# A change to a kernel

A Trainium2 kernel in raw Bass. Each change is traced through the code before it is run; then its result is given, and at the end why.

## The inputs

From the reference program:

~~~python
kernel_name = 'mk_gnn_resnorm_d4_gnn_r8_548fa7'
~~~

The reference program's inputs, by name, type and shape:

~~~text
x: float32 [6250, 128]
src: int32 [106250]
dst: int32 [106250]
edge_type_4: int32 [106250]
L0_gnn_W_proj: float32 [128, 128]
L0_gnn_a_src: float32 [1, 4, 32]
L0_gnn_a_tgt: float32 [1, 4, 32]
L0_gnn_bias: float32 [128]
L1_gnn_W_msg: float32 [128, 128]
L1_gnn_W_self: float32 [128, 128]
L1_gnn_b_self: float32 [128]
L1_gnn_gamma: float32 [128]
L1_gnn_beta: float32 [128]
L2_gnn_w_i: float32 [128]
L2_gnn_w_j: float32 [128]
L3_gnn_weight: float32 [5, 128, 128]
L3_gnn_bias: float32 [5, 128]
~~~

## The kernel

This version passes the check below. Parts that the changes do not touch are left out, as marked.

~~~python
import numpy as np
from contextlib import ExitStack
import concourse.bass as bass
from concourse import mybir
FP = mybir.dt.float32
BF = mybir.dt.bfloat16
I32 = mybir.dt.int32
ALU = mybir.AluOpType
ACT = mybir.ActivationFunctionType
AXX = mybir.AxisListType.X
RMAX = bass.bass_isa.ReduceOp.max
ds = bass.ds
P = 128
N = 6250
E = 106250
D = 128
H = 4
DH = D // H
R = 4
NB = -(-N // P)
NP = NB * P
LAST = N - (NB - 1) * P
U = 8
RING = 4
K = -(-E // (P * U * RING)) * U * RING
GROUPS = K // U
LAPS = K // (U * RING)
AHEAD = U * RING
TG = -(-K // P)
KP = TG * P
W = 32
WIDE = NP + W
# ... lines 33 to 35 left out
TINY = 1e-37
SPREAD = 60.0
NODE_TURNS = 7
LN_EPS = 1e-5
SLOPE0, SLOPE2 = 0.2, 0.01
HALF = 4 * P
class Chain:
    def __init__(self, eng, sem, start=0):
        self.eng, self.sem, self.start, self.n = eng, sem, start, 0
    def step(self, ins):
        self.n += 1
        ins.then_inc(self.sem, 1)
        self.eng.wait_ge(self.sem, self.start + self.n)
def per(ap, n):
    return ap.unsqueeze(len(ap.shape)).to_broadcast([*ap.shape, n])
def times(ap, n):
    return ap.unsqueeze(1).to_broadcast([ap.shape[0], n, *ap.shape[1:]])
def build(nc, x, xT, src, dst, etype, w_proj, a_src, a_tgt, bias0, w_msgT, w_selfT, b_self,
# ... lines 54 to 56 left out
    with ctx:
        def sb(name, shape, dt=FP):
            return ctx.enter_context(nc.sbuf_tensor(name, shape, dt))
        def sem(name):
            return nc.alloc_semaphore(name=name)
        def dram(name, shape, dt=FP):
            return nc.dram_tensor(name, shape, dt, kind="Internal").ap()
        DSTP = dram("dst_padded", (KP * P + 1,), I32)
        SRCP = dram("src_padded", (KP * P,), I32)
# ... lines 66 to 71 stand in the diff
        V2 = dram("table2v", (NP, 2))
        T2 = dram("table2", (NP, D + 2))
        T3 = dram("table3", (R * NP, D))
        IDX3D = dram("index3", (P, KP), I32)
        RUNS = dram("running_max", ((K + U) * P, D))
        XBUF = sb("XBUF", [P, WIDE])
        X = XBUF[:, 0:NP].rearrange("p (b f) -> p b f", f=D)
        DEN = XBUF[0:1 + H, :]
        ACC = sb("ACC", [P, WIDE])
        BUF = sb("BUF", [P, H * WIDE])
        TB = BUF[:, :].rearrange("p (h n) -> p h n", h=H)
        HS = BUF[:, 0:NP].rearrange("p (b f) -> p b f", f=D)
        UB = BUF[:, WIDE:2 * WIDE]
        AGG = BUF[:, 2 * WIDE:2 * WIDE + NP].rearrange("p (b f) -> p b f", f=D)
        OLO = BUF[:, 3 * WIDE:3 * WIDE + U * P].rearrange("p (u n) -> p u n", u=U)
        IDX3 = BUF[:, 4 * WIDE - KP:4 * WIDE].bitcast(I32)
        LO = BUF[:, 2 * WIDE:2 * WIDE + KP]
        HI = BUF[:, 2 * WIDE + KP:2 * WIDE + 2 * KP]
        REL0 = sb("REL0", [P, KP])
        REL = sb("REL", [P, KP])
        PEN = sb("PEN", [P, KP])
        SRC = sb("SRC", [P, KP], I32)
        BASE0 = sb("BASE0", [1, KP])
        BASE = sb("BASE", [1, KP], I32)
        SHIFT = sb("SHIFT", [P, 1])
        FLAG = sb("FLAG", [P, 4], I32)
        IOTA = sb("IOTA", [P, P])
        IDENT = sb("IDENT", [P, P])
# ... lines 100 to 104 left out
        SC = sb("SC", [P, 16])
# ... lines 106 to 112 left out
        RDEN = sb("RDEN", [P, NB])
        VC = sb("VC", [P, NB, 2])
        ONE = sb("ONE", [P, P])
        ZERO = sb("ZERO", [P, U * W])
        G = sb("G", [P, RING, U, D + H])
        IC = sb("IC", [P, RING * U], I32)
        SEL = sb("SEL", [P, 2, U, W])
        PROD = sb("PROD", [P, U * H, W])
        Z = sb("Z", [P, U, H])
        ZL = sb("ZL", [P, 2, U, H])
        ZMAX = sb("ZMAX", [P, U, H])
        WE = sb("WE", [P, 2, U, 1 + H])
        GW = sb("GW", [P, 2, U, D])
        GF = G[:].rearrange("p r u f -> p (r u f)")
        SA, SX, YS, SD = (GF[:, i * 2 * HALF:(i + 1) * 2 * HALF].rearrange("p (q n) -> p q n", q=2) for i in range(4))
        SD = SD[0:1 + H]
# ... lines 129 to 131 left out
        WB = PROD[:].rearrange("p u n -> p (u n)")
        ST = sb("ST", [P, NB, 2 * H])
        BN6 = sb("BN6", [P, 2, 4, 6])
        SM = sb("SM", [P, 2, 4, 8])
        PS = [ctx.enter_context(nc.psum_tensor(f"PS{i}", [P, 512], FP)) for i in range(8)]
# ... lines 137 to 140 left out
        def pass_wait(eng):
            eng.sem_inc(passed, 1)
        def half(turn, b):
            return turn * 2 + b, 4 - b, turn * 7 + 4 * b, turn * 7 * P + HALF * b
        def passes(eng):
            return eng.value_load(FLAG[0:1, 0:1], min_val=1, max_val=NP // W + 1)
        def tiles_of(eng, turn, b):
            return eng.snap(turn * (U * RING) + b * U, min_val=0, max_val=K - U)
        def edge_lists():
            tiles = lambda i: BUF[:, i * KP:(i + 1) * KP].rearrange("p (g e) -> p g e", e=P)
            Fd, Fp, Fs, Ft, F1 = (tiles(i) for i in range(5))
            Rd, Rp, Rs, Rt = (BUF[:, i * KP:(i + 1) * KP].bitcast(I32).rearrange("p (g e) -> p g e", e=P)
# ... lines 153 to 158 stand in the diff
            far, zero = (BUF[0:1, 11 * KP + i * NPAD:11 * KP + i * NPAD + NPAD // 2].bitcast(I32) for i in range(2))
            neg = sb("neg", [1, 1], I32)
            pads, padded, rows_in = sem("pads"), sem("padded"), sem("rows_in")
            iotas, red_in, red_out = sem("iotas"), sem("red_in"), sem("red_out")
# ... lines 163 to 168 stand in the diff
                def _(sp):
                    for to, of in ((DSTP[1:1 + E], dst), (SRCP[0:E], src), (TYPP[0:E], etype)):
                        sp.dma_start(to.rearrange("(a b) -> a b", b=850),
                                     of.rearrange("(a b) -> a b", b=850)).then_inc(padded, 16)
                    sp.wait_ge(pads, 1)
                    sp.dma_start(DSTP[0:1].unsqueeze(0), neg[:]).then_inc(padded, 16)
                    for h in range(2):
                        for to, of in ((DSTP[1 + E:], far), (SRCP[E:], zero), (TYPP[E:], zero)):
                            sp.dma_start(to[h * (NPAD // 2):(h + 1) * (NPAD // 2)].unsqueeze(0), of).then_inc(padded, 16)
                    sp.wait_ge(padded, 10 * 16)
                    lay = lambda y: y.rearrange("(g p e) -> p g e", p=P, e=P)
                    for to, of in ((Rd, DSTP[1:]), (Rp, DSTP[0:KP * P]), (Rs, SRCP), (Rt, TYPP)):
                        sp.dma_start(to, lay(of)).then_inc(rows_in, 16)
                    sp.wait_ge(base_ready, 1)
# ... lines 183 to 194 stand in the diff
                    g.memset(neg[:], -1)
                    g.memset(zero, 0)
                    g.drain().then_inc(pads, 1)
                    g.iota(IOTA[:], [[1, P]], base=0, channel_multiplier=0,
                           allow_small_or_imprecise_dtypes=True)
                    g.iota(ipart, [[1, 1]], base=0, channel_multiplier=1,
                           allow_small_or_imprecise_dtypes=True)
                    g.drain().then_inc(iotas, 1)
                    pool.wait_ge(red_in, 1)
                    g.partition_all_reduce(SC[:, 4:6], SC[:, 2:4], P, RMAX).then_inc(red_out, 1)
                @block.vector
                def _(dve):
                    ch = Chain(dve, chain)
                    v.memset(EPS[:], LN_EPS)
                    v.memset(ONE[:], 1.0)
                    v.memset(BASE[:], 0)
                    dve.wait_ge(iotas, 1)
                    v.tensor_scalar(IDENT[:], IOTA[:], ipart, None, ALU.is_equal).then_inc(ident_ready, 1)
                    dve.wait_ge(rows_in, 64)
                    v.tensor_copy(Fd, Rd)
# ... lines 215 to 220 stand in the diff
                    ch.step(v.scalar_tensor_tensor(F1, Fd, float(N), Fd, ALU.is_lt, ALU.mult))
                    ch.step(v.tensor_tensor(F1, F1, per(bmin[:], P), ALU.subtract))
                    ch.step(v.tensor_reduce(SC[:, 2:3], flat(F1), AXX, ALU.max))
                    ch.step(v.tensor_tensor(F1, Fp, Fd, ALU.subtract))
                    ch.step(v.tensor_reduce(SC[:, 3:4], flat(F1), AXX, ALU.max))
                    dve.sem_inc(red_in, 1)
                    ch.step(v.tensor_tensor(F1, Fp, Fd, ALU.not_equal))
                    v.tensor_tensor(Fd, Fd, per(bmin[:], P), ALU.subtract)
                    ch.step(v.scalar_tensor_tensor(Ft, Ft, float(NP), Fs, ALU.mult, ALU.add))
# ... lines 230 to 233 left out
                    for n, to in enumerate((REL0, SRC, idx3)):
                        for h, (g0, g1) in enumerate(((0, 4), (4, TG))):
                            dve.wait_ge(turned, 2 * n + h + 1)
                            ins = v.tensor_copy(to[:, g0 * P:g1 * P], PS[2 * n + h][:, 0:(g1 - g0) * P])
# ... lines 238 to 247 left out
                def _(pe):
                    pe.wait_ge(ident_ready, 1)
                    pe.wait_ge(rows_ready, 1)
                    for n, lst in enumerate((Fd, Fs, Ft)):
                        for h, (g0, g1) in enumerate(((0, 4), (4, TG))):
                            for i in range(g0, g1):
                                last = t.transpose(PS[2 * n + h][:, (i - g0) * P:(i - g0 + 1) * P],
                                                   lst[:, i, :], IDENT[:])
                            last.then_inc(turned, 1)
        def table0():
            x_in, w_in, zeroed, w_ready = sem("t0_x_in"), sem("t0_w_in"), sem("t0_zeroed"), sem("t0_w_ready")
# ... lines 259 to 261 left out
            WTB = WB[:, 0:H * D].rearrange("p (h m) -> p h m", h=H)
# ... lines 263 to 313 left out
                def _(pool):
                    pool.wait_ge(red_in, 1)
                    g.partition_all_reduce(SC[:, 8:12], SC[:, 0:4], P, RMAX).then_inc(red_out, 1)
# ... lines 317 to 357 left out
        def number(pss, turn, b):
            return (pss * LAPS + turn) * RING + b
        def first_indices(rows, ready):
            a.copy(IC[:], rows[:, 0:AHEAD]).then_inc(ready, RING)
        def next_indices(act, rows, pss, turn, b, rows_used, ready):
            k = act.snap(turn * AHEAD + (b * U + AHEAD), min_val=AHEAD, max_val=K + AHEAD - U)
            act.wait_ge(rows_used, number(pss, turn, b) + 1)
            a.copy(IC[:, b * U:(b + 1) * U], rows[:, ds(k, U)]).then_inc(ready, 1)
# ... lines 366 to 382 left out
        def place_windows(ch):
            v.tensor_scalar(BASE[:], BASE0[:], SHIFT[0:1, 0:1], float(NP), ALU.add, ALU.min)
            ch.step(v.tensor_scalar(REL[:], REL0[:], SHIFT[:, 0:1], None, ALU.subtract))
            v.tensor_scalar(PEN[:], REL[:], 0.0, GONE, ALU.is_lt, ALU.mult)
            ch.step(v.tensor_scalar(PROD[:].rearrange("p u n -> p (u n)")[:, 0:KP], REL[:], float(W), GONE, ALU.is_ge, ALU.mult))
            v.tensor_scalar(SHIFT[:], SHIFT[:], float(W), None, ALU.add)
            ch.step(v.tensor_tensor(PEN[:], PEN[:], PROD[:].rearrange("p u n -> p (u n)")[:, 0:KP], ALU.add))
            pass_wait(ch.eng)
        def select(b, k):
            return v.tensor_tensor(SEL[:, b % 2], times(IOTA[:, 0:W], U), per(REL[:, ds(k, U)], W), ALU.is_equal)
        def add_sums(dve, regs, before, parity, sum_chain, den_chain=None):
# ... lines 394 to 417 left out
                def _(sp):
                    sp.wait_ge(cum_ready, 1)
                    sp.dma_start(CUMD.unsqueeze(0), CUM).then_inc(cum_out, 16)
                    sp.wait_ge(cum_out, 16)
# ... lines 422 to 434 left out
                def _(pool):
                    gather_rows(pool, T0, D + H, ic_ready, opened, gathered, rows_used, 0)
                    pool.wait_ge(red_in, 1)
                    g.partition_all_reduce(SC[:, 1:2], SC[:, 0:1], P, RMAX).then_inc(red_out, 1)
# ... lines 439 to 533 left out
                def _(pool):
                    gather_rows(pool, T1, D, ic_ready, opened, gathered, pe_done, 2)
# ... lines 536 to 588 left out
                def _(sp):
                    with sp.If(sp.value_load(FLAG[0:1, 2:3], min_val=0, max_val=1) > 0):
                        with sp.Fori(0, K) as tile:
                            edge_nodes(sp, tile, nodes, read, arrived)
                        sp.wait_ge(arrived, 32 * K)
                    sp.nop()
                @block.scalar
                def _(act):
                    with act.If(act.value_load(FLAG[0:1, 2:3], min_val=0, max_val=1) > 0):
                        with act.Fori(0, K) as tile:
                            act.wait_ge(read, tile + 1)
                            a.copy(IC[:, 0:1], SRC[:, ds(tile, 1)]).then_inc(ic_ready, 1)
                    act.nop()
# ... lines 602 to 710 left out
        def exact3():
# ... lines 712 to 717 left out
            with nc.Block() as block:
                @block.sync
                def _(sp):
                    with sp.If(sp.value_load(FLAG[0:1, 1:2], min_val=0, max_val=1) > 0):
                        with sp.Fori(0, K) as tile:
                            edge_nodes(sp, tile, nodes, read, arrived)
                        sp.wait_ge(arrived, 32 * K)
                    sp.nop()
# ... lines 726 to 736 left out
                def _(act):
                    with act.If(act.value_load(FLAG[0:1, 1:2], min_val=0, max_val=1) > 0):
# ... lines 739 to 742 left out
                        with act.Fori(0, NB) as blk:
                            act.wait_ge(taken, blk + 1)
                            a.copy(GW[:, 0, 0, :], ACC[:, ds(blk * P, P)]).then_inc(col_ready, 1)
                    act.nop()
                @block.tensor
                def _(pe):
                    with pe.If(pe.value_load(FLAG[0:1, 1:2], min_val=0, max_val=1) > 0):
                        with pe.Fori(0, K) as tile:
                            pe.wait_ge(gathered, tile * 16 + 16)
                            t.transpose(PS[0][:, 0:P], G[:, 0, 0, 0:D], IDENT[:]).then_inc(turned, 1)
                        with pe.Fori(0, NB) as blk:
                            pe.wait_ge(col_ready, blk + 1)
                            t.transpose(PS[1][:, 0:P], GW[:, 0, 0, :], IDENT[:]).then_inc(col_done, 1)
                    pe.nop()
                @block.vector
                def _(dve):
                    with dve.If(dve.value_load(FLAG[0:1, 1:2], min_val=0, max_val=1) > 0):
                        v.memset(ACC[:], -BIG).then_inc(chain, 1)
                        dve.sem_inc(read, 1)
                        with dve.Fori(0, K) as tile:
                            dve.wait_ge(arrived, tile * 32 + 32)
                            v.tensor_scalar(near[0:1, 0:P], nodes[0:1, P:2 * P], NP, None, ALU.min).then_inc(go, 1)
                            dve.wait_ge(go, tile + 1)
                            dve.wait_ge(turned, tile + 1)
                            pass_wait(dve)
                            with dve.Fori(0, P) as e:
                                to = dve.value_load(near[0:1, ds(e, 1)], min_val=0, max_val=NP)
# ... lines 770 to 773 left out
                        dve.wait_ge(chain, K * P + 1)
                        dve.sem_inc(all_done, 1)
                        dve.sem_inc(taken, 1)
                        with dve.Fori(0, NB) as blk:
# ... lines 778 to 784 stand in the diff
            gathered = [sem(f"ev_gathered{b}") for b in range(RING)]
            STEPS = 7
            HOTW = GW[:, :, :, 0:NB]
# ... lines 788 to 856 stand in the diff
            acc_chain, chain = sem("e2_acc"), sem("e2_chain")
            pass_chain, zeroed = sem("e2_pass"), sem("e2_zeroed")
            gathered = [sem(f"e2_gathered{b}") for b in range(RING)]
            STEPS = 6
            with nc.Block() as block:
                @block.scalar
                def _(act):
                    first_indices(SRC, ic_ready)
                    with act.Fori(0, passes(act)) as pss:
                        with act.Fori(0, LAPS) as turn:
                            for b in range(RING):
                                act.wait_ge(z_ready, number(pss, turn, b) + 1)
                                a.activation(WE[:, b % 2, :, 0], ZL[:, b % 2, :, 0], ACT.Exp).then_inc(w_ready, 1)
                                k = act.snap(turn * AHEAD + (b * U + AHEAD), min_val=AHEAD, max_val=K + AHEAD - U)
                                act.wait_ge(pe_done, number(pss, turn, b) + 3)
                                a.copy(IC[:, b * U:(b + 1) * U], SRC[:, ds(k, U)]).then_inc(ic_ready, 1)
                @block.gpsimd
                def _(pool):
                    gather_rows(pool, T2, D + 2, ic_ready, opened, gathered, pe_done, 2)
                @block.tensor
                def _(pe):
                    t.matmul(PS[1][:, 0:U * W], ZERO[:, 0:P], ZERO[:], start=True, stop=True).then_inc(pe_done, 2)
                    with pe.Fori(0, passes(pe)) as pss:
                        pe.wait_ge(opened, pss + 1)
                        pe.sem_inc(passed, 1)
                        with pe.Fori(0, LAPS) as turn:
                            for b in range(RING):
                                i = number(pss, turn, b)
                                pe.wait_ge(sel_ready, i + 1)
                                pe.wait_ge(gathered[b], turn * (16 * U) + 16 * U)
                                pe.wait_ge(added, i + 1)
                                for u in range(U):
                                    last = t.matmul(PS[b % 2][:, u * W:(u + 1) * W], G[:, b, u, 0:D],
                                                    SEL[:, b % 2, u, :], start=True, stop=True)
                                last.then_inc(pe_done, 1)
                @block.vector
                def _(dve):
                    regs = [[dve.alloc_register(f"e2_base{q}_{u}") for u in range(U)] for q in range(2)]
# ... lines 895 to 900 left out
                    with dve.Fori(0, np_) as pss:
# ... lines 902 to 904 left out
                        with dve.Fori(0, LAPS) as turn:
                            for b in range(RING):
                                i = number(pss, turn, b)
                                k = tiles_of(dve, turn, b)
                                cg = Chain(dve, chain, i * STEPS)
# ... lines 910 to 965 left out
                def _(pool):
                    with pool.Fori(0, LAPS) as turn:
                        for b in range(RING):
                            pool.wait_ge(ic_ready, turn * RING + b + 1)
                            pass_wait(pool)
                            gather_group(pool, T3, D, b, gathered)
# ... lines 972 to 1077 left out
                def _(act):
                    with act.Fori(0, NODE_TURNS) as turn:
                        for b in range(2):
                            i, nb, blk, col = half(turn, b)
                            act.wait_ge(pe_done, i + 1)
                            a.copy(SA[:, b, 0:nb * P], ACC[:, ds(col, nb * P)])
                            a.copy(SD[:, b, 0:nb * P], DEN[:, ds(col, nb * P)]).then_inc(sums_ready, 1)
# ... lines 1085 to 1171 left out
                def _(pool):
                    pool.sem_inc(x_done, 2)
                    with pool.Fori(0, NODE_TURNS) as turn:
                        for b in range(2):
                            i, nb, blk, col = half(turn, b)
                            pool.wait_ge(sx_ready, i + 1)
                            g.tensor_copy(X[:, ds(blk, nb), :], rows(SX[:, b], nb)).then_inc(x_done, 1)
# ... lines 1179 to 1215 left out
                def _(sp):
                    sp.dma_start(WS[:, 0:D], w_msgT).then_inc(w_in, 16)
                    sp.dma_start(GA, gamma.to_broadcast([P, D])).then_inc(w_in, 16)
                    sp.dma_start(BE, beta.to_broadcast([P, D])).then_inc(w_in, 16)
                    sp.wait_ge(w_in, 48)
                @block.scalar
                def _(act):
                    with act.Fori(0, NODE_TURNS) as turn:
                        for b in range(2):
                            i, nb, blk, col = half(turn, b)
                            act.wait_ge(root_in, i + 1)
                            a.activation(SM[:, b, 0:nb, 2], SM[:, b, 0:nb, 5], ACT.Sqrt,
                                         bias=EPS[:]).then_inc(root_out, 1)
                @block.gpsimd
                def _(pool):
                    with pool.Fori(0, NODE_TURNS) as turn:
                        for b in range(2):
                            i, nb, blk, col = half(turn, b)
                            pool.wait_ge(pe_done, i + 1)
                            pool.sem_inc(going, 1)
                            g.tensor_copy(SA[:, b, 0:nb * P], ACC[:, ds(col, nb * P)]).then_inc(sums_ready, 1)
# ... lines 1237 to 1288 left out
                def _(sp):
                    sp.dma_start(WS[:, 0:1], w_i).then_inc(w_in, 16)
                    sp.dma_start(WS[:, 1:2], w_j).then_inc(w_in, 16)
                    sp.wait_ge(w_in, 32)
# ... lines 1293 to 1390 left out
                def _(act):
                    with act.Fori(0, NODE_TURNS) as turn:
                        for b in range(2):
                            i, nb, blk, col = half(turn, b)
                            act.wait_ge(pe_done, i + 1)
                            a.copy(SA[:, b, 0:nb * P], ACC[:, ds(col, nb * P)]).then_inc(sums_ready, 1)
# ... lines 1397 to 1420 left out
        def open3():
# ... lines 1422 to 1427 left out
            MS = BUF[:, 3 * WIDE:3 * WIDE + 8 * R * D].rearrange("p (q b m) -> p q b m", q=2, b=4)
            BR = WB[:, 0:R * D]
# ... lines 1430 to 1512 left out
        def take_maxima():
# ... lines 1514 to 1516 left out
                def _(pool):
                    for blk in range(NB):
                        pool.indirect_dma_start(out=AGG[:, blk, :], out_offset=None, in_=RUNS,
                                                in_offset=bass.IndirectOffsetOnAxis(ap=ENDI[:, blk:blk + 1], axis=0)
                                                ).then_inc(got, 16)
                    pool.wait_ge(got, NB * 16)
        def finish():
            chain, loop_chain, more = sem("f_chain"), sem("f_lchain"), sem("f_more")
            root_in, root_out, stored = sem("f_rin"), sem("f_rout"), sem("f_stored")
            STEPS = 6
            with nc.Block() as block:
                @block.scalar
                def _(act):
                    act.wait_ge(root_in, 1)
                    a.activation(RSTD[:], RSTD[:], ACT.Sqrt, bias=EPS[:]).then_inc(root_out, 1)
                @block.vector
                def _(dve):
                    with dve.Fori(0, NODE_TURNS) as turn:
                        for b in range(2):
# ... lines 1536 to 1542 left out
                            pass_wait(dve)
# ... lines 1544 to 1546 left out
                    with dve.Fori(0, NODE_TURNS) as turn:
                        for b in range(2):
                            i, nb, blk, col = half(turn, b)
                            cm = Chain(dve, more, i * 2)
                            cm.step(v.tensor_tensor(X[:, ds(blk, nb), :], X[:, ds(blk, nb), :],
                                                    per(RSTD[:, ds(blk, nb)], D), ALU.mult))
                            cm.step(v.tensor_tensor(X[:, ds(blk, nb), :], X[:, ds(blk, nb), :],
                                                    per(NBIA[:, ds(blk, nb)], D), ALU.add))
                            pass_wait(dve)
                @block.sync
                def _(sp):
                    sp.wait_ge(more, 4 * NODE_TURNS)
# ... lines 1559 to 1566 stand in the diff
            nc.all_engine_barrier()
def kernel(x, src, dst, edge_type_4, L0_gnn_W_proj, L0_gnn_a_src, L0_gnn_a_tgt, L0_gnn_bias, L1_gnn_W_msg,
           L1_gnn_W_self, L1_gnn_b_self, L1_gnn_gamma, L1_gnn_beta, L2_gnn_w_i, L2_gnn_w_j, L3_gnn_weight,
# ... lines 1570 to 1588 left out
~~~

## The check

Each version is built for the chip and then run in the instruction-level simulator with its race detector on. The run must end, and the outputs must be finite and agree with the reference within bounds. A version can fail by a data race, a semaphore race, a deadlock, NaN or inf, wrong values, a read of memory that it has not written, or a refusal by the build. The simulator fills memory that was never written with NaN and refuses most reads of bytes that still belong to an earlier tile.

## Change 1, to the kernel above

~~~diff
--- before.py
+++ after.py
@@ -66,6 +66,7 @@
         TYPP = dram("type_padded", (KP * P,), I32)
         BASED = dram("window_base", (KP,))
         MASKD = dram("run_mask", (KP * P,), BF)
+        LOD = dram("source_in_block", (KP * P,), BF)
         CUMD = dram("edges_up_to", (NP,))
         T0 = dram("table0", (NP, D + H))
         T1 = dram("table1", (NP, D))
@@ -153,6 +154,7 @@
                               for i in range(5, 9))
             flat = lambda y: y.rearrange("p g e -> p (g e)")
             MK = BUF[:, 9 * KP:9 * KP + KP // 2].bitcast(BF).rearrange("p (g e) -> p g e", e=P)
+            LB = BUF[:, 9 * KP + KP // 2:10 * KP].bitcast(BF).rearrange("p (g e) -> p g e", e=P)
             idx3 = BUF[:, 10 * KP:11 * KP].bitcast(I32)
             bmin = sb("bmin", [P, TG])
             NPAD = KP * P - E
@@ -163,6 +165,7 @@
             ident_ready, rows_ready, turned = sem("ident_ready"), sem("rows_ready"), sem("turned")
             base_ready, mask_ready, stored = sem("base_ready"), sem("mask_ready"), sem("stored")
             base_in, chain, idx3_ready = sem("base_in"), sem("list_chain"), sem("idx3_ready")
+            lo_ready = sem("lo_ready")
             ipart = SC[:, 0:1]
             with nc.Block() as block:
                 @block.sync
@@ -183,12 +186,14 @@
                     sp.dma_start(BASED.rearrange("(g p) -> p g", p=P), bmin[:], allow_slow_non_contiguous=True).then_inc(stored, 16)
                     sp.wait_ge(stored, 16)
                     sp.dma_start(BASE0[:], BASED.unsqueeze(0)).then_inc(base_in, 16)
+                    sp.wait_ge(lo_ready, 1)
+                    sp.dma_start(LOD.rearrange("(g p e) -> p g e", p=P, e=P), LB[:]).then_inc(stored, 16)
                     sp.wait_ge(mask_ready, 1)
                     sp.dma_start(MASKD.rearrange("(g p e) -> p g e", p=P, e=P), MK[:]).then_inc(stored, 16)
                     sp.wait_ge(idx3_ready, 1)
                     sp.dma_start(IDX3D, idx3).then_inc(stored, 16)
                     sp.wait_ge(base_in, 16)
-                    sp.wait_ge(stored, 48)
+                    sp.wait_ge(stored, 64)
                 @block.gpsimd
                 def _(pool):
                     g.memset(far, FAR)
@@ -215,6 +220,8 @@
                     v.tensor_copy(Fp, Rp)
                     v.tensor_copy(Fs, Rs)
                     ch.step(v.tensor_copy(Ft, Rt))
+                    ch.step(v.tensor_scalar(Rs, Rs, P - 1, None, ALU.bitwise_and))
+                    v.tensor_copy(LB, Rs).then_inc(lo_ready, 1)
                     ch.step(v.tensor_reduce(bmin[:], Fd, AXX, ALU.min))
                     ch.step(v.tensor_scalar(bmin[:], bmin[:], float(NP - W), None, ALU.min))
                     dve.sem_inc(base_ready, 1)
@@ -778,7 +785,7 @@
                             dve.wait_ge(col_done, blk + 1)
                             v.tensor_copy(AGG[:, ds(blk, 1), :], PS[1][:, 0:P].unsqueeze(1)).then_inc(taken, 1)
                     dve.nop()
-        def edges2v():
+        def edges2v_wide():
             ic_ready, opened, hot_ready, pe_done = sem("ev_ic"), sem("ev_opened"), sem("ev_hot"), sem("ev_pe")
             rows_used, z_ready, w_ready, last_sum = sem("ev_used"), sem("ev_z"), sem("ev_w"), sem("ev_last")
             chain, pass_chain, zeroed = sem("ev_chain"), sem("ev_pass"), sem("ev_zeroed")
@@ -788,69 +795,231 @@
             with nc.Block() as block:
                 @block.scalar
                 def _(act):
-                    first_indices(SRC, ic_ready)
-                    with act.Fori(0, passes(act)) as pss:
-                        with act.Fori(0, LAPS) as turn:
-                            for b in range(RING):
-                                act.wait_ge(z_ready, number(pss, turn, b) + 1)
-                                a.activation(WE[:, b % 2, :, 0], ZL[:, b % 2, :, 0], ACT.Exp).then_inc(w_ready, 1)
-                                next_indices(act, SRC, pss, turn, b, rows_used, ic_ready)
+                    with act.If(act.value_load(FLAG[0:1, 3:4], min_val=0, max_val=1) > 0):
+                        first_indices(SRC, ic_ready)
+                        with act.Fori(0, passes(act)) as pss:
+                            with act.Fori(0, LAPS) as turn:
+                                for b in range(RING):
+                                    act.wait_ge(z_ready, number(pss, turn, b) + 1)
+                                    a.activation(WE[:, b % 2, :, 0], ZL[:, b % 2, :, 0], ACT.Exp).then_inc(w_ready, 1)
+                                    next_indices(act, SRC, pss, turn, b, rows_used, ic_ready)
                 @block.gpsimd
                 def _(pool):
-                    gather_rows(pool, V2, 2, ic_ready, opened, gathered, rows_used, 0)
+                    with pool.If(pool.value_load(FLAG[0:1, 3:4], min_val=0, max_val=1) > 0):
+                        gather_rows(pool, V2, 2, ic_ready, opened, gathered, rows_used, 0)
                 @block.tensor
                 def _(pe):
-                    t.matmul(PS[0][:, 0:NB], ZERO[:, 0:P], ZERO[:, 0:NB], start=True, stop=False).then_inc(pe_done, 1)
-                    with pe.Fori(0, passes(pe)) as pss:
-                        with pe.Fori(0, LAPS) as turn:
-                            for b in range(RING):
-                                pe.wait_ge(hot_ready, number(pss, turn, b) + 1)
-                                for u in range(U):
-                                    last = t.matmul(PS[0][:, 0:NB], OLO[:, u, :], HOTW[:, b % 2, u, :],
-                                                    start=False, stop=False)
-                                last.then_inc(pe_done, 1)
-                    t.matmul(PS[0][:, 0:NB], ZERO[:, 0:P], ZERO[:, 0:NB], start=False, stop=True).then_inc(last_sum, 1)
-                @block.vector
-                def _(dve):
-                    regs = [dve.alloc_register(f"ev_base_{u}") for u in range(U)]
-                    v.memset(SHIFT[:], 0.0).then_inc(zeroed, 1)
-                    dve.wait_ge(zeroed, 1)
-                    with dve.Fori(0, passes(dve)) as pss:
-                        place_windows(Chain(dve, pass_chain, pss * 3))
-                        dve.wait_ge(opened, pss + 1)
-                        pass_wait(dve)
-                        with dve.Fori(0, LAPS) as turn:
-                            for b in range(RING):
-                                i = number(pss, turn, b)
-                                k = tiles_of(dve, turn, b)
-                                cg = Chain(dve, chain, i * STEPS)
-                                dve.reg_load(regs, BASE[0:1, ds(k, U)])
-                                cg.step(select(b, k))
-                                for u in range(U):
-                                    w = dve.snap(regs[u], min_val=0, max_val=NP)
-                                    ins = v.tensor_tensor(PROD[:, u, :], SEL[:, b % 2, u, :], UB[:, ds(w, W)], ALU.mult)
-                                cg.step(ins)
-                                cg.step(v.tensor_reduce(Z[:, :, 0], PROD[:, 0:U, :], AXX, ALU.add))
-                                dve.wait_ge(gathered[b], turn * (16 * U) + 16 * U)
-                                cg.step(v.tensor_tensor(Z[:, :, 0], Z[:, :, 0], G[:, b, :, 0], ALU.add))
-                                cg.step(v.scalar_tensor_tensor(Z[:, :, 0], Z[:, :, 0], SLOPE2, Z[:, :, 0],
-                                                               ALU.mult, ALU.max))
-                                cg.step(v.tensor_tensor(Z[:, :, 0], Z[:, :, 0], G[:, b, :, 1], ALU.subtract))
-                                v.tensor_tensor(ZL[:, b % 2, :, 0], Z[:, :, 0], PEN[:, ds(k, U)],
-                                                ALU.add).then_inc(z_ready, 1)
-                                dve.sem_inc(rows_used, 1)
-                                dve.wait_ge(pe_done, i + 1)
-                                v.tensor_tensor(OLO, times(IOTA[:], U), per(LO[:, ds(k, U)], P), ALU.is_equal)
-                                cg.step(v.tensor_tensor(HOTW[:, b % 2], times(IOTA[:, 0:NB], U),
-                                                        per(HI[:, ds(k, U)], NB), ALU.is_equal))
-                                dve.wait_ge(w_ready, i + 1)
-                                v.tensor_tensor(HOTW[:, b % 2], HOTW[:, b % 2], per(WE[:, b % 2, :, 0], NB),
-                                                ALU.mult).then_inc(hot_ready, 1)
-                                assert cg.n == STEPS
-                    dve.wait_ge(last_sum, 1)
-                    ce = Chain(dve, zeroed, 1)
-                    ce.step(v.tensor_scalar(RDEN[:], PS[0][:, 0:NB], TINY, None, ALU.max))
-                    ce.step(v.reciprocal(RDEN[:], RDEN[:]))
+                    with pe.If(pe.value_load(FLAG[0:1, 3:4], min_val=0, max_val=1) > 0):
+                        t.matmul(PS[0][:, 0:NB], ZERO[:, 0:P], ZERO[:, 0:NB], start=True, stop=False).then_inc(pe_done, 1)
+                        with pe.Fori(0, passes(pe)) as pss:
+                            with pe.Fori(0, LAPS) as turn:
+                                for b in range(RING):
+                                    pe.wait_ge(hot_ready, number(pss, turn, b) + 1)
+                                    for u in range(U):
+                                        last = t.matmul(PS[0][:, 0:NB], OLO[:, u, :], HOTW[:, b % 2, u, :],
+                                                        start=False, stop=False)
+                                    last.then_inc(pe_done, 1)
+                        t.matmul(PS[0][:, 0:NB], ZERO[:, 0:P], ZERO[:, 0:NB], start=False, stop=True).then_inc(last_sum, 1)
+                @block.vector
+                def _(dve):
+                    with dve.If(dve.value_load(FLAG[0:1, 3:4], min_val=0, max_val=1) > 0):
+                        regs = [dve.alloc_register(f"ev_base_{u}") for u in range(U)]
+                        v.memset(SHIFT[:], 0.0).then_inc(zeroed, 1)
+                        dve.wait_ge(zeroed, 1)
+                        with dve.Fori(0, passes(dve)) as pss:
+                            place_windows(Chain(dve, pass_chain, pss * 3))
+                            dve.wait_ge(opened, pss + 1)
+                            pass_wait(dve)
+                            with dve.Fori(0, LAPS) as turn:
+                                for b in range(RING):
+                                    i = number(pss, turn, b)
+                                    k = tiles_of(dve, turn, b)
+                                    cg = Chain(dve, chain, i * STEPS)
+                                    dve.reg_load(regs, BASE[0:1, ds(k, U)])
+                                    cg.step(select(b, k))
+                                    for u in range(U):
+                                        w = dve.snap(regs[u], min_val=0, max_val=NP)
+                                        ins = v.tensor_tensor(PROD[:, u, :], SEL[:, b % 2, u, :], UB[:, ds(w, W)], ALU.mult)
+                                    cg.step(ins)
+                                    cg.step(v.tensor_reduce(Z[:, :, 0], PROD[:, 0:U, :], AXX, ALU.add))
+                                    dve.wait_ge(gathered[b], turn * (16 * U) + 16 * U)
+                                    cg.step(v.tensor_tensor(Z[:, :, 0], Z[:, :, 0], G[:, b, :, 0], ALU.add))
+                                    cg.step(v.scalar_tensor_tensor(Z[:, :, 0], Z[:, :, 0], SLOPE2, Z[:, :, 0],
+                                                                   ALU.mult, ALU.max))
+                                    cg.step(v.tensor_tensor(Z[:, :, 0], Z[:, :, 0], G[:, b, :, 1], ALU.subtract))
+                                    v.tensor_tensor(ZL[:, b % 2, :, 0], Z[:, :, 0], PEN[:, ds(k, U)],
+                                                    ALU.add).then_inc(z_ready, 1)
+                                    dve.sem_inc(rows_used, 1)
+                                    dve.wait_ge(pe_done, i + 1)
+                                    v.tensor_tensor(OLO, times(IOTA[:], U), per(LO[:, ds(k, U)], P), ALU.is_equal)
+                                    cg.step(v.tensor_tensor(HOTW[:, b % 2], times(IOTA[:, 0:NB], U),
+                                                            per(HI[:, ds(k, U)], NB), ALU.is_equal))
+                                    dve.wait_ge(w_ready, i + 1)
+                                    v.tensor_tensor(HOTW[:, b % 2], HOTW[:, b % 2], per(WE[:, b % 2, :, 0], NB),
+                                                    ALU.mult).then_inc(hot_ready, 1)
+                                    assert cg.n == STEPS
+                        dve.wait_ge(last_sum, 1)
+                        ce = Chain(dve, zeroed, 1)
+                        ce.step(v.tensor_scalar(RDEN[:], PS[0][:, 0:NB], TINY, None, ALU.max))
+                        ce.step(v.reciprocal(RDEN[:], RDEN[:]))
+        def edges2v_near():
+            lo_in = [sem("en_lo_in0"), sem("en_lo_in1")]
+            lo_hot, v_ready, place_ready, place_copied = sem("en_lohot"), sem("en_v"), sem("en_place"), sem("en_copied")
+            block_ready, z_ready, w_ready = sem("en_block"), sem("en_z"), sem("en_w")
+            hot_ready, summed, last_sum, begun = sem("en_hot"), sem("en_summed"), sem("en_last"), sem("en_begun")
+            chain, pass_chain, zeroed, split = sem("en_chain"), sem("en_pass"), sem("en_zeroed"), sem("en_split")
+            numbered = sem("en_numbered")
+            L, STEPS = U * P, 7
+            PLACE = GF[:, 0:2 * L].rearrange("p (q u n) -> p q u n", q=2, u=U)
+            LOB = GF[:, 2 * L:3 * L].bitcast(BF).rearrange("p (q e) -> p q e", q=2)
+            LOT = GF[:, 3 * L:4 * L].bitcast(BF).rearrange("p (q e) -> p q e", q=2)
+            HOTW = GW[:, :, :, 0:NB]
+            at = 3 * WIDE
+            PICK = PROD[:].rearrange("p u n -> p (u n)")[:, U * W:U * W + U * NB].rearrange("p (u n) -> p u n", u=U)
+            BLOCK = BUF[:, at:at + 2 * U * NB].rearrange("p (q u n) -> p q u n", q=2, u=U)
+            at += 2 * U * NB
+            ROW = BUF[:, at:at + 4 * U].rearrange("p (r u) -> p r u", u=U)
+            PART, REST = BUF[:, at + 4 * U:at + 4 * U + 1], BUF[:, at + 40:at + 40 + NB]
+            at += 40 + NB
+            SPLIT = BUF[:, at:at + 3 * 32].bitcast(BF).rearrange("p (r n) -> p r n", r=3)
+            SPLIT = SPLIT[:, :, 0:NB]
+            IDB = BUF[:, at + 96:at + 96 + P // 2].bitcast(BF)
+            def near(eng):
+                return eng.value_load(FLAG[0:1, 3:4], min_val=0, max_val=1) < 1
+            with nc.Block() as block:
+                @block.sync
+                def _(sp):
+                    with sp.If(near(sp)):
+                        with sp.Fori(0, passes(sp)) as pss:
+                            with sp.Fori(0, LAPS) as turn:
+                                for b in range(RING):
+                                    sp.wait_ge(lo_hot, number(pss, turn, b) + 1)
+                                    sp.dma_start(LOB[:, b % 2, :], LOD[ds(turn * (RING * L) + b * L, L)].unsqueeze(0)
+                                                 .to_broadcast([P, L])).then_inc(lo_in[b % 2], 16)
+                        sp.wait_ge(lo_hot, passes(sp) * GROUPS + 1)
+                        sp.dma_start(LOB[:, 0, :], LOD[0:L].unsqueeze(0).to_broadcast([P, L])).then_inc(lo_in[0], 16)
+                @block.scalar
+                def _(act):
+                    with act.If(near(act)):
+                        with act.Fori(0, passes(act)) as pss:
+                            with act.Fori(0, LAPS) as turn:
+                                for b in range(RING):
+                                    i, q = number(pss, turn, b), b % 2
+                                    act.wait_ge(place_ready, i + 2)
+                                    act.wait_ge(summed, i + 1)
+                                    a.copy(PLACE[:, q, 0:4, :], PS[3 + 2 * q][:].rearrange("p (u n) -> p u n", u=4))
+                                    a.copy(PLACE[:, q, 4:8, :],
+                                           PS[4 + 2 * q][:].rearrange("p (u n) -> p u n", u=4)).then_inc(place_copied, 1)
+                                    act.wait_ge(z_ready, i + 1)
+                                    a.activation(WE[:, q, :, 0], ZL[:, q, :, 0], ACT.Exp).then_inc(w_ready, 1)
+                @block.gpsimd
+                def _(pool):
+                    with pool.If(near(pool)):
+                        g.iota(PART, [[1, 1]], base=0, channel_multiplier=1,
+                               allow_small_or_imprecise_dtypes=True)
+                        g.drain().then_inc(numbered, 1)
+                        with pool.Fori(0, passes(pool)) as pss:
+                            with pool.Fori(0, LAPS) as turn:
+                                for b in range(RING):
+                                    i, q = number(pss, turn, b), b % 2
+                                    pool.wait_ge(block_ready, i + 1)
+                                    pool.wait_ge(summed, i + 1)
+                                    pool.wait_ge(w_ready, i + 1)
+                                    pass_wait(pool)
+                                    g.tensor_tensor(HOTW[:, q], BLOCK[:, q], per(WE[:, q, :, 0], NB),
+                                                    ALU.mult).then_inc(hot_ready, 1)
+                def add_group(q):
+                    for u in range(U):
+                        last = t.matmul(PS[0][:, 0:NB], PLACE[:, q, u, :], HOTW[:, q, u, :], start=False, stop=False)
+                    last.then_inc(summed, 1)
+                @block.tensor
+                def _(pe):
+                    with pe.If(near(pe)):
+                        t.matmul(PS[0][:, 0:NB], ZERO[:, 0:P], ZERO[:, 0:NB], start=True, stop=False).then_inc(begun, 1)
+                        pe.sem_inc(summed, 1)
+                        pe.sem_inc(place_copied, 2)
+                        pe.sem_inc(place_ready, 1)
+                        pe.wait_ge(split, 1)
+                        with pe.Fori(0, passes(pe)) as pss:
+                            with pe.Fori(0, LAPS) as turn:
+                                for b in range(RING):
+                                    i, q = number(pss, turn, b), b % 2
+                                    pe.wait_ge(lo_hot, i + 3)
+                                    for u in range(U):
+                                        for r in range(3):
+                                            last = t.matmul(PS[1 + q][:, u * NB:(u + 1) * NB],
+                                                            LOT[:, q, u * P:(u + 1) * P], SPLIT[:, r, :],
+                                                            start=r == 0, stop=r == 2)
+                                    last.then_inc(v_ready, 1)
+                                    pe.wait_ge(place_copied, i + 1)
+                                    for u in range(U):
+                                        last = t.matmul(PS[3 + 2 * q + u // 4][:, (u % 4) * P:(u % 4 + 1) * P],
+                                                        LOT[:, q, u * P:(u + 1) * P], IDB, start=True, stop=True)
+                                    last.then_inc(place_ready, 1)
+                                    pe.wait_ge(place_copied, i + 2)
+                                    pe.wait_ge(hot_ready, i + 2)
+                                    add_group(1 - q)
+                        pe.wait_ge(place_copied, passes(pe) * GROUPS + 2)
+                        pe.wait_ge(hot_ready, passes(pe) * GROUPS + 2)
+                        add_group(1)
+                        t.matmul(PS[0][:, 0:NB], ZERO[:, 0:P], ZERO[:, 0:NB], start=False, stop=True).then_inc(last_sum, 1)
+                def place_hot(dve, count, q):
+                    dve.wait_ge(lo_in[q], count)
+                    v.tensor_scalar(LOT[:, q, :], LOB[:, q, :], PART, None, ALU.is_equal).then_inc(lo_hot, 1)
+                @block.vector
+                def _(dve):
+                    with dve.If(near(dve)):
+                        regs = [dve.alloc_register(f"en_base_{u}") for u in range(U)]
+                        ce = Chain(dve, zeroed)
+                        v.memset(GW[:], 0.0)
+                        v.memset(PLACE, 0.0)
+                        v.memset(SHIFT[:], 0.0)
+                        v.tensor_copy(IDB, IDENT[:])
+                        ce.step(v.tensor_copy(SPLIT[:, 0], VC[:, :, 0]))
+                        ce.step(v.tensor_tensor(REST, VC[:, :, 0], SPLIT[:, 0], ALU.subtract))
+                        ce.step(v.tensor_copy(SPLIT[:, 1], REST))
+                        ce.step(v.tensor_tensor(REST, REST, SPLIT[:, 1], ALU.subtract))
+                        ce.step(v.tensor_copy(SPLIT[:, 2], REST))
+                        dve.sem_inc(split, 1)
+                        dve.sem_inc(hot_ready, 2)
+                        dve.sem_inc(lo_hot, 2)
+                        dve.wait_ge(numbered, 1)
+                        place_hot(dve, 16, 0)
+                        with dve.Fori(0, passes(dve)) as pss:
+                            place_windows(Chain(dve, pass_chain, pss * 3))
+                            with dve.Fori(0, LAPS) as turn:
+                                for b in range(RING):
+                                    i, q = number(pss, turn, b), b % 2
+                                    k = tiles_of(dve, turn, b)
+                                    cg = Chain(dve, chain, i * STEPS)
+                                    own, shift, score = ROW[:, 0], ROW[:, 1], ROW[:, 2]
+                                    dve.reg_load(regs, BASE[0:1, ds(k, U)])
+                                    select(b, k)
+                                    dve.wait_ge(place_ready, i + 1)
+                                    place_hot(dve, ((pss * LAPS + turn) * 2 + (b + 1) // 2) * 16 + 16, 1 - q)
+                                    dve.wait_ge(hot_ready, i + 1)
+                                    cg.step(v.tensor_tensor(BLOCK[:, q], times(IOTA[:, 0:NB], U),
+                                                            per(HI[:, ds(k, U)], NB), ALU.is_equal))
+                                    dve.sem_inc(block_ready, 1)
+                                    dve.wait_ge(v_ready, i + 1)
+                                    cg.step(v.tensor_tensor(PICK, PS[1 + q][:, 0:U * NB].rearrange("p (u n) -> p u n", u=U),
+                                                            BLOCK[:, q], ALU.mult))
+                                    for u in range(U):
+                                        w = dve.snap(regs[u], min_val=0, max_val=NP)
+                                        v.tensor_tensor(PROD[:, u, :], SEL[:, q, u, :], UB[:, ds(w, W)], ALU.mult)
+                                    cg.step(v.tensor_reduce(own, PICK, AXX, ALU.add))
+                                    v.tensor_reduce(Z[:, :, 0], PROD[:, 0:U, :], AXX, ALU.add)
+                                    cg.step(v.tensor_scalar(shift, own, SC[:, 0:1], None, ALU.add))
+                                    v.tensor_tensor(score, own, Z[:, :, 0], ALU.add)
+                                    cg.step(v.scalar_tensor_tensor(shift, shift, SLOPE2, shift, ALU.mult, ALU.max))
+                                    cg.step(v.scalar_tensor_tensor(score, score, SLOPE2, score, ALU.mult, ALU.max))
+                                    cg.step(v.tensor_tensor(score, score, shift, ALU.subtract))
+                                    v.tensor_tensor(ZL[:, q, :, 0], score, PEN[:, ds(k, U)],
+                                                    ALU.add).then_inc(z_ready, 1)
+                                    assert cg.n == STEPS
+                        dve.wait_ge(last_sum, 1)
+                        ce.step(v.tensor_scalar(RDEN[:], PS[0][:, 0:NB], TINY, None, ALU.max))
+                        ce.step(v.reciprocal(RDEN[:], RDEN[:]))
         def edges2():
             ic_ready, opened, sel_ready, pe_done = sem("e2_ic"), sem("e2_opened"), sem("e2_sel"), sem("e2_pe")
             rows_used, z_ready, w_ready, added = sem("e2_used"), sem("e2_z"), sem("e2_w"), sem("e2_added")
@@ -1559,8 +1728,8 @@
                     sp.dma_start(out[0:(NB - 1) * P].rearrange("(b p) f -> p b f", p=P), X[:, 0:NB - 1, :]).then_inc(stored, 16)
                     sp.dma_start(out[(NB - 1) * P:N], X[0:LAST, NB - 1, :]).then_inc(stored, 16)
                     sp.wait_ge(stored, 32)
-        for stage in (edge_lists, table0, exact0, edges0, close0, open1, edges1, close1, open2, exact2, edges2v,
-                      table2, edges2, close2, open3, edges3, take_maxima, exact3, finish):
+        for stage in (edge_lists, table0, exact0, edges0, close0, open1, edges1, close1, open2, exact2, edges2v_wide,
+                      edges2v_near, table2, edges2, close2, open3, edges3, take_maxima, exact3, finish):
             before = nc.snapshot_sems()
             stage()
             nc.clear_and_free_semaphores(nc.allocated_since(before))
~~~

### Trace

1. The hunks in order.
 - New DRAM tensor `LOD`, bf16, `KP * P` elements.
 - New view `LB` over BUF columns 9.5*KP to 10*KP, and new semaphore `lo_ready`.
 - SP stores `LB` to `LOD`. The final wait on `stored` goes from 48 to 64.
 - Vector masks `Rs` in place and copies it to `LB`.
 - `edges2v` becomes `edges2v_wide`, each engine body under `If(FLAG[3] > 0)`.
 - New stage `edges2v_near` under `FLAG[3] < 1`. It uses GF (PLACE, LOB, LOT), GW, PROD, BUF from 3*WIDE, PS0 to PS6 and new semaphores.
 - The stage list gains one entry.

2. Sizes. K = 26*32 = 832, TG = 7, KP = 896, GROUPS = 104, LAPS = 26, NB = 49, WIDE = 6304.
 - `LB` covers fp32 columns 8512 to 8960, which is 896 bf16 = 7*128. `MK` ends at 8512 and `idx3` starts at 8960, so nothing overlaps.
 - The GF views need 4*1024 = 4096 of 4224 columns.
 - BUF from 3*WIDE: BLOCK 0 to 784, ROW to 816, PART 816, REST 824 to 873, SPLIT 873 to 969, IDB 969 to 1033. This runs 9 columns past the extent of OLO. `IDX3` starts at 3*WIDE + 5408, so it stays clear.
 - PICK is PROD 256 to 648, while the products use 0 to 256.

3. Does masking `Rs` destroy something still needed? `v.tensor_copy(Fs, Rs)` precedes `ch.step(v.tensor_copy(Ft, Rt))`, whose wait on the in-order Vector queue also covers the Fs copy. Later printed lines use Fs. The mask is stepped before the copy to `LB`. Values 0 to 127 are exact in bf16. SP waits `lo_ready`. The increments of `stored` are BASED, LOD, MASKD and IDX3, four times 16 = 64, so all of them are awaited.

4. Layout. `LOD` element k*128+e is edge e of tile k. Group (turn, b) reads from turn*4096 + b*1024, which is tiles turn*32+b*8 onward and matches `tiles_of`. The last slice starts at 25*4096+3072 = 105472 and ends at 106496, below 114688.

5. LOB loads.
 - `lo_hot` starts at 2, and placing group j brings it to j+3.
 - SP loads group i at `lo_hot >= i+1`, which means group i-2 is placed. Groups 0 and 1 pass on the initial 2.
 - Counts in `place_hot`: b=0 places group 4t+1, needs (2t)*16+16. b=1 places 4t+2, (2t+1)*16+16. b=2 places 4t+3, same count on the other semaphore. b=3 places 4t+4, (2t+2)*16+16. All match the loads per parity.
 - The last trip places group 104*passes into q=0. SP's extra load after the loops supplies it.
 - Can two loads share one semaphore in flight, the mix the Trainium skill warns of under DMA completion? The second load of a parity waits until the first was consumed, so no.

6. LOT. DVE trip i overwrites LOT[1-q], last read by PE for group i-1. `wait_ge(place_ready, i + 1)` covers it: the initial value is 1 and PE trip i-1 brings it to i+1. PE trip i waits `lo_hot >= i+3`, which is group i placed.

7. PSUM.
 - PS[1+q] is rewritten by PE trip i+2 after `lo_hot >= i+5`. That comes from DVE trip i+1, after the stepped PICK read of trip i.
 - PS3 to PS6: PE trip i+2 waits `place_copied >= i+3`, which ACT reaches after copying group i. The other parity uses other banks.
 - DVE reads PS0 only after `last_sum`.
 - In PS[1+q], each u has start on r=0, which clears the bits of the whole bank. Is an open group broken? Each u finishes its three terms before the next starts, and the Trainium skill's PSUM page says only bits are cleared, so data stays.

8. PLACE, HOTW, WE, BLOCK.
 - `summed` starts at 1 and PE trip i brings it to i+2. ACT and Pool for group i wait i+1, which means group i-2 is added and the slot is free.
 - PE trip i waits `place_copied >= i+2` and `hot_ready >= i+2`, which is group i-1 ready, then `add_group(1 - q)`. Trip 0 adds memset zeros, ordered by `split`.
 - The tail waits passes*104+2 and adds q=1. The last group number is odd, so this is right.
 - BLOCK[q] is rewritten after `hot_ready >= i+1`, Pool's group i-2. That same wait implies `w_ready` i-1, so ZL[q] is free too.

9. Semaphore mixing. `place_copied` gets 2 from PE and then ACT's. ACT's first needs `place_ready >= 2`, issued later by PE. `hot_ready` gets 2 from DVE before `block_ready`, which Pool needs. `lo_hot` is all DVE. Every order is fixed.

10. Deadlock for trips 0 and 1. DVE 0 passes `place_ready >= 1`, places group 1 and waits `v_ready >= 1`. PE 0 has `lo_hot >= 3`, writes v and place, adds zeros. DVE gives `z_ready`, ACT gives `w_ready`, Pool reaches 3 on `hot_ready`. PE 1 waits exactly 3, and DVE 1 needs only `v_ready` 2, sent before that wait. A middle trip repeats this with a lag of one, so no cycle forms.

11. Vector body. Steps: BLOCK, PICK, own, shift, shift, score, score = 7, equal to STEPS. SEL completes before BLOCK's wait, the products before the `own` wait, Z before the first `shift` wait, and `score` before the second. PICK has one PSUM input. Pool touches only SBUF. The bf16 operands meet bf16 operands in the matmuls.

12. Arithmetic. LOT.T @ SPLIT gives v[LO, block], and BLOCK picks HI. Three bf16 parts carry 24 bits. LOT.T @ IDB gives the one-hot rows that OLO held. The sum lands in PS0 as [LO, HI], the same as the wide form.

13. Open points. Who writes `FLAG[..., 3:4]`, and does `SC[:, 0:1]` hold the all-partition maximum that formed V2's shift? The deciding lines are left out. FLAG already has four columns, and columns 0 to 2 have printed readers. If exact2 had altered V2's shift while column 3 was 0, the denominators would differ, but nothing printed shows it.

14. The old `If` bodies end in a `nop`, the new ones do not. Bodies ending in a bare `Fori` stand in the kernel, so an empty tail exists already; no printed line decides this for `If`.

15. Forecast: all traced counts close. The riskiest access is the LOT overwrite under PE, closed by `dve.wait_ge(place_ready, i + 1)`. What remains is wrong values through the unseen FLAG and SC writers. A pass is expected.

Verdict before the run: it passes the check (chance of passing: 73 in 100).

### Result

The version passed the check.

## Why change 1 passed

A near version was refused by the build:

~~~text
AssertionError: tensor_tensor on nc.gpsimd: is_equal with in0 dt.float32, in1 dt.float32 and out dt.float32 has no Pool-engine datapath: with a floating-point out the Pool engine runs only pow, or add, subtract and mult on floating-point inputs (neuron-cc: NCC_IBIR766 "the Pool engine only supports pow/add/subtract/mult for float TensorTensor", or NCC_IXCG966 / NCC_IXCG083 when in0 is a 32- or 64-bit integer); use nc.vector.tensor_tensor
  line 1742, in build: stage()
  line 920, in edges2v_near: @block.gpsimd
  line 927, in _: block_hot(pool, 0, 0, 0)
  line 918, in block_hot: g.tensor_tensor(BLOCK[:, q], times(IOTA[:, 0:NB], U), per(HI[:, ds(k, U)], NB),
~~~

From that version to this one (the hunks that bear on the fault; 4 others are left out):

~~~diff
--- before.py
+++ after.py
@@ -913,9 +913,4 @@
                                     act.wait_ge(z_ready, i + 1)
                                     a.activation(WE[:, q, :, 0], ZL[:, q, :, 0], ACT.Exp).then_inc(w_ready, 1)
-                def block_hot(pool, i, q, k):
-                    pool.wait_ge(looked, i + 1)
-                    pass_wait(pool)
-                    g.tensor_tensor(BLOCK[:, q], times(IOTA[:, 0:NB], U), per(HI[:, ds(k, U)], NB),
-                                    ALU.is_equal).then_inc(block_ready, 1)
                 @block.gpsimd
                 def _(pool):
@@ -924,12 +919,8 @@
                                allow_small_or_imprecise_dtypes=True)
                         g.drain().then_inc(numbered, 1)
-                        pool.sem_inc(looked, 2)
-                        block_hot(pool, 0, 0, 0)
                         with pool.Fori(0, passes(pool)) as pss:
                             with pool.Fori(0, LAPS) as turn:
                                 for b in range(RING):
                                     i, q = number(pss, turn, b), b % 2
-                                    k = pool.snap(turn * AHEAD + (b * U + U), min_val=U, max_val=K)
-                                    block_hot(pool, i + 1, 1 - q, k)
                                     pool.wait_ge(block_ready, i + 1)
                                     pool.wait_ge(summed, i + 1)
@@ -1008,9 +998,11 @@
                                     dve.wait_ge(place_ready, i + 1)
                                     place_hot(dve, ((pss * LAPS + turn) * 2 + (b + 1) // 2) * 16 + 16, 1 - q)
-                                    dve.wait_ge(block_ready, i + 1)
+                                    dve.wait_ge(hot_ready, i + 1)
+                                    cg.step(v.tensor_tensor(BLOCK[:, q], times(IOTA[:, 0:NB], U),
+                                                            per(HI[:, ds(k, U)], NB), ALU.is_equal))
+                                    dve.sem_inc(block_ready, 1)
                                     dve.wait_ge(v_ready, i + 1)
                                     cg.step(v.tensor_tensor(PICK, PS[1 + q][:, 0:U * NB].rearrange("p (u n) -> p u n", u=U),
                                                             BLOCK[:, q], ALU.mult))
-                                    dve.sem_inc(looked, 1)
                                     for u in range(U):
                                         w = dve.snap(regs[u], min_val=0, max_val=NP)
~~~

The easiest place to break is the block one-hot: which engine builds it, and when `BLOCK[:, q]` may be overwritten. The near version built it on Pool in `block_hot`, with `ALU.is_equal` and fp32 inputs and output. The build refused that. Its message states the rule: with a floating-point out, Pool runs only pow, or add, subtract and mult on floating-point inputs.

This version has `cg.step(v.tensor_tensor(BLOCK[:, q], ...` on Vector. Pool's only remaining `tensor_tensor` multiplies fp32 `BLOCK` by fp32 `WE` into fp32 `HOTW`, which the message allows.

The move needs an order in both directions.
- Before the write, `dve.wait_ge(hot_ready, i + 1)` protects the slot. `hot_ready` starts at 2 and Pool's group j brings it to j+3, so i+1 means that group i-2 has finished reading the same parity.
- After the write, `cg.step` waits for completion, and only then `dve.sem_inc(block_ready, 1)` lets Pool past `block_ready >= i + 1`. The stepped write also covers the PICK product.

The near run stopped at the build, so it shows only the operand rule. These waits were traced in the code, and their removal was not run. The check's pass does not say which side of the `FLAG` column 3 test ran, and it settles nothing about the chip.

The trace in hindsight. The forecast was right. Steps 5 to 10 decided it. Recounted, they hold: `lo_hot` j+3, `place_ready` i+1, `hot_ready` i+2 for group i-1, and the last group passes*104-1 is odd.

Step 11 covers Pool legality only with "Pool touches only SBUF". It does not test the ALU op against Pool's datapath, which is where the near version failed; the remaining mult is legal by the message.

Step 14 is false in "The old `If` bodies end in a `nop`": each printed `nop`, such as `act.nop()`, stands after the `If`, at the indentation of its `with`. The pass settles that the build accepts the new form.

Step 13 rested on left-out lines. The pass shows no fault from the `FLAG` and `SC` values in this run, but not which branch ran.

To carry over. When elementwise work is given to Pool or shared with it, check each op and its dtypes against the engine's allowed list (for `tensor_tensor` with a floating-point out: pow, or add, subtract, mult on floating-point inputs), then recount the handshake on the shared slot in both directions.
